# A change to a kernel

A Trainium2 kernel in raw Bass. Each change is traced through the code before it is run; then its result is given, and at the end why.

## The inputs

From the reference program:

~~~python
kernel_name = 'mk_adj_preln_d4_adj_r2_7f5823'
~~~

The reference program's inputs, by name, type and shape:

~~~text
x: float32 [4096, 128]
adj: float32 [4096, 4096]
L0_gnn_weight: float32 [128, 128]
L0_gnn_bias: float32 [128]
L1_gnn_beta: float32 [1]
L2_gnn_W: float32 [128, 128]
L2_gnn_b: float32 [128]
L3_gnn_kernels: float32 [2, 128, 64]
L3_gnn_att_kernels: float32 [2, 128]
~~~

## The kernel

This version passes the check below. Parts that the changes do not touch are left out, as marked.

~~~python
from contextlib import ExitStack
import concourse.bass as bass
from concourse import mybir
P = 128
F = 128
N = 4096
T = N // P
HEADS = 2
FH = F // HEADS
NB = 512
J = N // NB
GRID = P // HEADS
CHUNK = 4
# ... lines 14 to 20 stand in the diff
TINY = 1e-18
F32_MIN = -3.4028234663852886e38
F32_MAX = 3.4028234663852886e38
ALU = mybir.AluOpType
# ... lines 25 to 30 stand in the diff
U8 = mybir.dt.uint8
AX_X = mybir.AxisListType.X
RMAX = bass.bass_isa.ReduceOp.max
RADD = bass.bass_isa.ReduceOp.add
class Tally:
    def __init__(self, sem):
        self.sem, self.n = sem, 0
    def up(self, ins):
        ins.then_inc(self.sem, 1)
        self.n = self.n + 1
        return ins
    def wait(self, eng):
        eng.wait_ge(self.sem, self.n)
class looped:
    def __init__(self, eng, count, *tallies):
        self.eng, self.count, self.tallies = eng, count, tallies
    def __enter__(self):
        self.cm = self.eng.Fori(0, self.count)
        i = self.cm.__enter__()
        self.base = [t.n for t, _ in self.tallies]
        for (t, per), b in zip(self.tallies, self.base):
            t.n = i * per + b
        return i
    def __exit__(self, *exc):
        r = self.cm.__exit__(*exc)
        for (t, per), b in zip(self.tallies, self.base):
            t.n = b + self.count * per
        return r
def build(nc, x, adj_t, w0, b0, beta, w2t, b2, k3, att, out):
    with ExitStack() as ctx:
        def sb(name, shape, dt):
            return ctx.enter_context(nc.sbuf_tensor(name, shape, dt))
        sems = {}
        def sem(name):
            if name not in sems:
# ... lines 66 to 83 stand in the diff
        ring0 = view(41088, 8192, F32).rearrange("p (b c) -> p b c", c=NB)
        STAGES, TQ, NQ = 4, 4, 256
        stage = view(49408, 16384, F32).rearrange("p (s t n) -> p s t n", s=STAGES, n=NQ)
        key_diag = view(41088, 8192, BF16).rearrange("p (t k) -> p t k", k=P)
        slots = view(65792, 512, F32).rearrange("p (b k) -> p b k", b=2)
        keys = view(25728, 4096, F32).rearrange("p (i k) -> p i k", k=KEEP)
        tmp = [view(b, 4096, I32) for b in (0, 4096)]
        tri = view(8192, 512, F32)
        flag = view(8704, 128, F32)
        cnt = view(8832, 128, F32)
        seen = view(8960, 128, F32)
# ... lines 95 to 107 stand in the diff
        tp = view(32768, 16384, F32).rearrange("p (t f) -> p t f", f=F)
        dt_ = view(32768, 16384, F32)
        hp = view(32768, 16640, F32).rearrange("p (t c) -> p t c", c=130)
        gs2 = view(32768, 24704, BF16).rearrange("p (t c) -> p t c", c=SPLIT_W)
# ... lines 112 to 118 stand in the diff
        steps = view(23296, 256, F32).rearrange("p (i h) -> p i h", h=HEADS)
        parts = view(23552, 512, F32)
        rest = view(24064, 512, F32)
# ... lines 122 to 124 left out
        RING = 5
        work3 = [view(b, 4096, F32).rearrange("p (h n) -> p h n", h=HEADS)
                 for b in (16384, 20480, 24576, 28672, 69888)]
# ... lines 128 to 136 stand in the diff
        stats = small[:, 0:192].rearrange("p (i c) -> p i c", c=6)
        mv = small[:, 192:256].rearrange("p (i c) -> p i c", c=2)
        rstd = small[:, 256:288]
        degs = small[:, 288:320]
        degp = small[:, 320:352]
        none = small[:, 352:384]
        normp = small[:, 384:416]
        neg_eps_inv = rstd
        misc = small[:, 416:512]
        eps_col = misc[:, 0:1]
        beta_col = misc[:, 1:2]
        nbeta = misc[:, 2:3]
        rowmax = misc[:, 3:4]
        rinv = misc[:, 4:8]
        zero_col = misc[:, 8:9]
        rowmax2 = misc[:, 27:28]
        trange = misc[:, 9:17]
        tstep = misc[:, 17:19]
        tmin = misc[:, 19:21]
        rinv2 = misc[:, 21:25]
# ... lines 157 to 167 stand in the diff
        zmax = rest[:, 0:HEADS * T].rearrange("p (h i) -> p h i", h=HEADS)
        theta = b2s[:].rearrange("p (h k) -> p h k", h=HEADS)
        cp = view(32768, 16640, F32).rearrange("p (t h c) -> p t h c", h=HEADS, c=FH + 1)
        ps = ctx.enter_context(nc.psum_tensor("ps", [P, 8, NB], F32))
# ... lines 172 to 174 left out
        def spread(a, t, k=1):
# ... lines 176 to 178 left out
            return v[:, bass.ds(t, k), :].rearrange("f o p -> f (o p)")
        def spread4(a, g):
            return a.rearrange("f (p t) -> f t p", t=T)[:, bass.ds(g * 4, 4), :]
        def sums1(b, s):
# ... lines 183 to 189 stand in the diff
            eng.sem_inc(sem("waits_passed"), 1)
        def tile(a, i):
            return a[:, bass.ds(i, 1), :].rearrange("p o f -> p (o f)")
        def col(a, i):
            return a[:, bass.ds(i, 1)]
        def blk(a, j, w=NB):
            return a[:, bass.ds(j * w, w)]
# ... lines 197 to 205 stand in the diff
                for q in range(QT):
                    sp.wait_ge(sem("cast"), b * QT + q + 1)
                    sp.dma_start(stage[:, q % STAGES], adj_spread[:, q * TQ:(q + 1) * TQ, bass.ds(b * NQ, NQ)]
                                 ).then_inc(sem(f"adj_in{q % STAGES}"), 16)
            sp.wait_ge(sem("agg0_used"), 2 + T)
            with nc.allow_non_contiguous_dma(reason="one word per node, once"):
                sp.dma_start(deg_dram.rearrange("(i q) -> q i", q=P), degs).then_inc(sem("deg_out"), 16)
            sp.wait_ge(sem("deg_out"), 16)
            sp.dma_start(degp, deg_dram.rearrange("(p t) -> p t", p=P)).then_inc(sem("deg_in"), 16)
            for u in range(2):
                sp.wait_ge(sem(f"v_stored{u}"), 16 * (T // 2))
# ... lines 217 to 226 stand in the diff
            sp.wait_ge(sem("rowt"), 1)
            sp.dma_start(rows_dram.rearrange("r a h (i q) -> (a h i) r q", q=P), rowt).then_inc(sem("rows_out"), 16)
            sp.wait_ge(sem("rows_out"), 16)
            sp.wait_ge(sem("ones"), 4)
            for h in range(HEADS):
                sp.dma_start(moving[32 * h:32 * h + 3, :], rows_dram[:, 0, h, :]).then_inc(sem("rank_in"), 16)
                sp.dma_start(fixed[32 * h + 3:32 * h + 6, :], rows_dram[:, 1, h, :]).then_inc(sem("rank_in"), 16)
            sp.wait_ge(sem("x3"), 1)
            sp.dma_start(out_rows, xr).then_inc(sem("out_stored"), 16)
            sp.wait_ge(sem("out_stored"), 16)
        def moments(dve, c, src, tiles):
            c.wait(dve)
            for i in tiles:
                c.up(nc.vector.bn_stats(tile(stats, i), tile(src, i)))
        def dve_front(dve, c, tag, src, ring):
# ... lines 242 to 249 left out
            with dve.Fori(0, J // 2) as g2:
                for u in range(2):
                    dve.wait_ge(sem("yt" + tag), g2 * 2 + u + 1)
                    for k in range(4):
                        i = g2 * 8 + u * 4 + k
                        ins = nc.vector.tensor_scalar(ring[:, u, k * F:(k + 1) * F], tile(src, i),
                                                      tile(mv, i)[:, 0:1], col(rstd, i), ALU.subtract, ALU.mult)
                    ins.then_inc(sem("y" + tag), 1)
        def pe_front(pe, tag, ring):
            pe.sem_inc(sem("yt" + tag), 2)
# ... lines 260 to 266 left out
        def act_front(act, tag, dst):
            act.sem_inc(sem("ht" + tag), 2)
            act.wait_ge(sem("var" + tag), 1)
            nc.scalar.activation(rstd, mv[:, :, 1], ACT.Sqrt, bias=eps_col).then_inc(sem("std" + tag), 1)
            with act.Fori(0, J // 2) as g2:
                for u in range(2):
                    act.wait_ge(sem("yt" + tag), g2 * 2 + u + 3)
                    nc.scalar.activation(blk(dst, g2 * 2 + u), ps[:, u, :], ACT.Relu).then_inc(sem("ht" + tag), 1)
        def pe_features(pe, tag, h, w):
            pe.wait_ge(sem("ht" + tag), 2 + J)
            for g2 in range(J // 2):
                for u in range(2):
                    pe.wait_ge(sem("g_read" + tag), g2 * 2 + u + 1)
                    for k in range(4):
                        ins = nc.tensor.matmul(ps[:, 2 + u, k * F:(k + 1) * F], spread(h, g2 * 8 + u * 4 + k), w,
                                               start=True, stop=True)
                    ins.then_inc(sem("g" + tag), 1)
        def act_features(act, tag, ring, dst, scale):
            act.wait_ge(sem("y" + tag), J)
            act.sem_inc(sem("g_read" + tag), 2)
# ... lines 287 to 301 left out
        def dve_features(dve, c, tag, ring, dst):
            dve.sem_inc(sem("part3" + tag), 2)
            dve.wait_ge(sem("y" + tag), J)
            c.up(nc.vector.memset(dst[:, :, 3 * F], 1.0))
            with looped(dve, J // 2, (c, 4)) as g2:
                for u in range(2):
                    r = ring[:, u].rearrange("p (k f) -> p k f", f=F)
                    d = [dst[:, bass.ds(g2 * 8 + u * 4, 4), s * F:(s + 1) * F] for s in range(3)]
                    dve.wait_ge(sem("part1" + tag), g2 * 2 + u + 1)
                    c.up(nc.vector.tensor_tensor(r, r, d[0], ALU.subtract))
# ... lines 312 to 314 left out
                    nc.vector.tensor_tensor(d[2], r, d[1], ALU.subtract).then_inc(sem("part3" + tag), 1)
            c.wait(dve)
            dve.wait_ge(sem("part3" + tag), 2 + J)
            nc.vector.memset(zero_col, 0.0).then_inc(sem("split" + tag), 1)
        def pe_aggregate(pe, i, u, tag, src, width, credit_wait):
            pe.wait_ge(sem("agg" + tag + "_used"), credit_wait)
            for t in range(T):
                ins = nc.tensor.matmul(ps[:, u, 0:width], adj8[:, t, i * P:(i + 1) * P], src[:, t, 0:width],
# ... lines 323 to 325 left out
        def _(pool):
            nc.gpsimd.memset(ident[:], 0.0).then_inc(sem("id0"), 1)
            nc.gpsimd.iota(grid[:], [[1, GRID]], base=0, channel_multiplier=0,
                           allow_small_or_imprecise_dtypes=True).then_inc(sem("id0"), 1)
            pool.wait_ge(sem("id0"), 2)
            nc.gpsimd.affine_select(out=ident[:], in_=ident[:], compare_op=ALU.not_equal, fill=1.0, base=0,
                                    pattern=[[-1, P]], channel_multiplier=1).then_inc(sem("ident"), 1)
            nc.gpsimd.iota(key_col, [[0, 1]], base=P, channel_multiplier=1,
                           allow_small_or_imprecise_dtypes=True).then_inc(sem("key_col"), 1)
            with pool.Fori(0, T // 2) as b:
                for u in range(2):
                    pool.wait_ge(sem("v"), b * 2 + u + 1)
                    pool.dma_start(table[bass.ds((b * 2 + u) * P, P), :], vring[:, u, :]
                                   ).then_inc(sem(f"v_stored{u}"), 16)
            pool.wait_ge(sem("agg0"), T)
# ... lines 341 to 380 stand in the diff
                for t in range(T):
                    pool.wait_ge(sem("pv1"), j * T + t + 1)
                    nc.gpsimd.tensor_scalar(work[:, t % 4, :], inv_bc[:, j * NB:(j + 1) * NB], neg_eps_inv[:, t:t + 1], 1.0,
                                            ALU.mult, ALU.add).then_inc(sem("den1"), 1)
# ... lines 385 to 391 left out
            nc.gpsimd.partition_all_reduce(trange[:, 4:8], trange[:, 0:4], P, RMAX).then_inc(sem("trange_all"), 1)
        @block.scalar
        def _(act):
            act.sem_inc(sem("cast"), STAGES)
# ... lines 396 to 401 left out
            act_front(act, "0", ht0)
            act_features(act, "0", ring0, gs, None)
            casts0(QT // 2, QT)
            with act.Fori(1, QB) as b:
                for q in range(QT):
                    act.wait_ge(sem(f"adj_in{q % STAGES}"), b * (16 * (QT // STAGES)) + 16 * (q // STAGES) + 16)
                    nc.scalar.activation(adj_u8[:, q * TQ:(q + 1) * TQ, bass.ds(b * NQ, NQ)], stage[:, q % STAGES],
                                         ACT.Copy, scale=ONE8).then_inc(sem("cast"), 1)
            act.sem_inc(sem("vt"), 2)
            with act.Fori(0, J // 2) as g2:
                for u in range(2):
                    act.wait_ge(sem("vt_ps"), g2 * 2 + u + 1)
# ... lines 414 to 420 stand in the diff
                    act.wait_ge(sem("mask"), r * 2 + 2)
                    nc.scalar.activation(column[:], adj_u8[:, :, bass.ds(n, 1)].rearrange("p t o -> p (t o)"),
                                         ACT.Copy, scale=1.0 / ONE8).then_inc(sem("column"), 1)
            act_front(act, "1", ht)
            act.sem_inc(sem("hp"), 2)
            with act.Fori(0, J // 2) as g2:
                for u in range(2):
                    act.wait_ge(sem("hp_ps"), g2 * 2 + u + 1)
                    nc.scalar.activation(hp[:, bass.ds(g2 * 8 + u * 4, 4), 0:F],
# ... lines 430 to 433 left out
            act.sem_inc(sem("inv_bc"), 2)
            with act.Fori(0, J // 2) as g2:
# ... lines 436 to 441 left out
            with act.Fori(0, J) as j:
                with act.Fori(0, T // 4) as tt:
# ... lines 444 to 454 left out
            act.sem_inc(sem("cp"), 2)
            with act.Fori(0, T // 4) as g2:
                for u in range(2):
                    t0 = g2 * 4 + u * 2
                    act.wait_ge(sem("cp_ps"), g2 * 2 + u + 1)
                    src = ps[:, 2 + u, 0:2 * (F + 2)].rearrange("p (k f) -> p k f", f=F + 2)
# ... lines 461 to 494 left out
        @block.tensor
        def _(pe):
# ... lines 497 to 503 stand in the diff
                    if i % (NQ // P) == 0:
                        pe.wait_ge(sem("cast"), i // (NQ // P) * QT + STAGES + QT)
# ... lines 506 to 513 left out
            for i in range(T):
                for k in range(CHUNKS):
                    if i * CHUNKS + k >= 4:
                        pe.wait_ge(sem("ranked"), i * CHUNKS + k - 3)
# ... lines 518 to 520 left out
                                               key_diag[:, tt, :], start=True, stop=True)
                    ins.then_inc(sem("key_ps"), 1)
# ... lines 523 to 530 stand in the diff
                for u in range(2):
                    pe.wait_ge(sem("vt"), g2 * 2 + u + 1)
                    for k in range(4):
# ... lines 534 to 543 stand in the diff
                    for half in range(2):
                        pe.wait_ge(sem("mask_used"), r * 2 + half + 1)
                        for t in range(T // 2):
                            tt = half * (T // 2) + t
                            ins = nc.tensor.matmul(ps[:, 4 * half + t // 4, (t % 4) * P:(t % 4 + 1) * P],
                                                   column[:, tt:tt + 1].to_broadcast([P, P]), ident_bf[:],
                                                   start=True, stop=True)
                        ins.then_inc(sem("mask"), 1)
            pe.wait_ge(sem("pooled"), 1)
            for g2 in range(J // 2):
                for u in range(2):
                    pe.wait_ge(sem("x0"), g2 * 2 + u + 1)
                    for k in range(4):
                        ins = nc.tensor.transpose(ps[:, u, k * P:(k + 1) * P], blk(dt_, g2 * 8 + u * 4 + k, P), ident[:])
# ... lines 558 to 560 left out
            for g2 in range(J // 2):
                for u in range(2):
                    pe.wait_ge(sem("hp"), g2 * 2 + u + 1)
                    for k in range(4):
                        ins = nc.tensor.transpose(ps[:, 2 + u, k * F:(k + 1) * F], spread(ht, g2 * 8 + u * 4 + k), ident[:])
                    ins.then_inc(sem("hp_ps"), 1)
            pe.wait_ge(sem("inv"), 1)
            for g in range(J):
                pe.wait_ge(sem("inv_bc"), g + 1)
                for k in range(4):
                    ins = nc.tensor.matmul(ps[:, g % 2, k * P:(k + 1) * P],
                                           normp[:, g * 4 + k:g * 4 + k + 1].to_broadcast([P, P]), ident[:],
# ... lines 573 to 576 left out
            pe.sem_inc(sem("pv1"), 4)
# ... lines 578 to 623 left out
            for g in range(J):
# ... lines 625 to 631 left out
                ins.then_inc(sem("cnt"), 1)
# ... lines 633 to 672 left out
        def _(dve):
            c = Tally(sem("dve_chain"))
            c.up(nc.vector.memset(zero_col, 0.0))
            dve.wait_ge(sem("ident"), 1)
            c.up(nc.vector.tensor_copy(ident_bf[:], ident[:]))
# ... lines 678 to 683 left out
            for t in range(T):
                ins = nc.vector.tensor_scalar(key_diag[:, t, :], ident[:], key_col, float(2 ** t), ALU.mult, ALU.mult)
            ins.then_inc(sem("key_diag"), 1)
            dve.wait_ge(sem("w_in"), 16 * 6)
            dve.sem_inc(sem("agg0_used"), 2)
            m = Tally(sem("match_chain"))
            def add0(i, u, stored, step):
                v = vring[:, u, :]
                if step == 0:
                    dve.wait_ge(sem("agg0"), i + 1)
                    if stored is not None:
                        dve.wait_ge(sem(f"v_stored{u}"), stored)
                    c.up(nc.vector.tensor_reduce(v, ps[:, u, 0:3 * F].rearrange("p (s f) -> p f s", s=3), AX_X, ALU.add))
# ... lines 697 to 703 stand in the diff
            def keep(i, u, k):
                if k == 0:
                    wait_reg(dve, sem("ranked"), i * CHUNKS + CHUNKS)
                if k == 2 * (KEEP // 8) - 1:
# ... lines 708 to 717 left out
            def rank0(i, u, stored, first=False):
                for k in range(CHUNKS):
                    wait_reg(dve, sem("key_ps"), i * CHUNKS + k + 1)
                    nc.vector.max(slots[:, u, k * 8:(k + 1) * 8], ps[:, 4 + k % 4, :]).then_inc(sem("ranked"), 1)
# ... lines 722 to 727 left out
            with looped(dve, T // 2 - 1, (c, 4), (m, 4 * (KEEP // 8))) as b:
                rank0(b * 2 + 2, 0, b * 16 + 16)
                rank0(b * 2 + 3, 1, b * 16 + 16)
            for k in range(2 * (KEEP // 8)):
# ... lines 732 to 734 left out
            c.up(nc.vector.tensor_scalar(none, degs, 0.0, F32_MIN, ALU.is_equal, ALU.mult))
            allk = keys.rearrange("p i k -> p (i k)")
            f0 = tmp[0].bitcast(F32)
            c.wait(dve)
            c.up(nc.vector.tensor_scalar(f0, allk, 0.0, None, ALU.is_gt))
            c.wait(dve)
# ... lines 741 to 842 stand in the diff
                    dve.wait_ge(sem("pooled_ps"), g2 * 2 + u + 1)
                    four = pooled[:, bass.ds(g2 * 8 + u * 4, 4), :].rearrange("p k f -> p (k f)")
                    nc.vector.tensor_tensor(four, four, ps[:, u, :], ALU.max).then_inc(sem("x0"), 1)
                    dve.wait_ge(sem("x0"), g2 * 2 + u + 3)
                    for k in range(4):
                        i = g2 * 8 + u * 4 + k
                        ins = nc.vector.scalar_tensor_tensor(tile(xr, i), tile(pooled, i), col(none, i),
                                                             tile(xr, i), ALU.add, ALU.add)
# ... lines 851 to 856 left out
            for t in range(T):
                c.wait(dve)
                c.up(nc.vector.tensor_tensor_reduce(work[:, 3, 0:F], hp[:, t, 0:F], hp[:, t, 0:F], 1.0, 0.0,
                                                    ALU.mult, ALU.add, normp[:, t:t + 1]))
            c.wait(dve)
            nc.vector.memset(zero_col, 0.0).then_inc(sem("sumsq"), 1)
            c.up(nc.vector.tensor_scalar(nbeta, beta_col, -1.0, None, ALU.mult))
# ... lines 864 to 870 left out
            nc.vector.tensor_scalar(neg_eps_inv, normp, -COS_EPS, None, ALU.mult).then_inc(sem("neg_eps_inv"), 1)
            nc.vector.memset(zero_col, 0.0).then_inc(sem("inv"), 1)
            with dve.Fori(0, J // 2) as g2:
                for u in range(2):
                    dve.wait_ge(sem("inv_bc"), g2 * 2 + u + 3)
                    four = spread4(ht, g2 * 2 + u)
                    nc.vector.tensor_tensor(four, four, spread4(inv_bc, g2 * 2 + u), ALU.mult).then_inc(sem("unit"), 1)
            dve.sem_inc(sem("cos1"), 4)
            dve.sem_inc(sem("x1b"), 2)
            def four_tiles(j, tt):
                def cosines(u):
# ... lines 882 to 885 left out
                    nc.vector.tensor_tensor(w, w, ps[:, u, :], ALU.mult).then_inc(sem("cos1"), 1)
                def masked(u):
                    w = work[:, u, :]
                    dve.wait_ge(sem("exp1"), j * T + tt * 4 + u + 1)
                    nc.vector.tensor_tensor(w, w, adj_u8[:, bass.ds(tt * 4 + u, 1), bass.ds(j * NB, NB)].rearrange(
                        "p o n -> p (o n)"), ALU.mult).then_inc(sem("prob1"), 1)
# ... lines 892 to 930 left out
            nc.vector.memset(zero_col, 0.0).then_inc(sem("deg1"), 1)
# ... lines 932 to 936 left out
            nc.vector.memset(zero_col, 0.0).then_inc(sem("deg_inv"), 1)
# ... lines 938 to 949 left out
            nc.vector.memset(zero_col, 0.0).then_inc(sem("att"), 1)
            dve.sem_inc(sem("agg2_used"), 2)
# ... lines 952 to 974 left out
            nc.vector.tensor_scalar(trange[:, 2:4], trange[:, 2:4], -1.0, None, ALU.mult).then_inc(sem("trange"), 1)
# ... lines 976 to 992 left out
            nc.vector.memset(zero_col, 0.0).then_inc(sem("ind"), 1)
            for g in range(J):
                dve.wait_ge(sem("cnt"), g + 1)
# ... lines 996 to 998 left out
                nc.vector.tensor_reduce(steps[:, 4 * g:4 * g + 4, :], reach.rearrange("p (i h k) -> p i h k", i=4, h=HEADS),
                                        AX_X, ALU.add).then_inc(sem("reach"), 1)
# ... lines 1001 to 1027 left out
            def masked3(g):
# ... lines 1029 to 1031 left out
                nc.vector.scalar_tensor_tensor(w, w, F32_MAX, adj8[:, t:t + 1, j * NB:(j + 1) * NB].to_broadcast(
                    [P, HEADS, NB]), ALU.min, ALU.mult).then_inc(sem("prob3"), 1)
# ... lines 1034 to 1056 left out
            nc.vector.memset(zero_col, 0.0).then_inc(sem("x3"), 1)
# ... lines 1058 to 1081 left out
~~~

## The check

Each version is built for the chip and then run in the instruction-level simulator with its race detector on. The run must end, and the outputs must be finite and agree with the reference within bounds. A version can fail by a data race, a semaphore race, a deadlock, NaN or inf, wrong values, a read of memory that it has not written, or a refusal by the build. The simulator fills memory that was never written with NaN and refuses most reads of bytes that still belong to an earlier tile.

## Change 1, to the kernel above

~~~diff
--- before.py
+++ after.py
@@ -14,7 +14,12 @@
 CHUNKS = T // CHUNK
 KEEP = 32
 KEY0 = 134 * P
-GATHERS = 4
+HEAD = 8
+GROUPS = ((0, HEAD, T), (T - HEAD, 0, HEAD))
+CLASSES = KEEP // 2 + 2
+ROW = KEEP // 2 + 1
+SLOTS = 8
+BODY = 16
 ROOM = 60.0
 LN_EPS = 1e-5
 COS_EPS = 1e-7
@@ -25,6 +30,7 @@
 ACT = mybir.ActivationFunctionType
 F32 = mybir.dt.float32
 BF16 = mybir.dt.bfloat16
+I16 = mybir.dt.int16
 FP8 = mybir.dt.float8e4
 I32 = mybir.dt.int32
 U32 = mybir.dt.uint32
@@ -66,18 +72,20 @@
                 sems[name] = ctx.enter_context(nc.semaphore(name))
             return sems[name]
         rows_dram = nc.dram_tensor("score_rows", (3, 2, HEADS, N), BF16).ap()
-        list_dram = nc.dram_tensor("dense_rows", (2 * N, 1), I32).ap()
+        list_dram = nc.dram_tensor("sorted_lists", (N, ROW), I32).ap()
+        pool_dram = nc.dram_tensor("pooled_rows", (N, F), F32).ap()
         table = nc.dram_tensor("v_table", (N + 1, F), F32).ap()
         deg_dram = nc.dram_tensor("deg_rows", (N,), F32).ap()
         adj8 = sb("adj8", [P, T, N], FP8)
         ONE8 = 56.0
         adj_u8 = adj8[:].bitcast(U8)
-        arena = sb("arena", [P, 73984 // 4], F32)
+        arena = sb("arena", [P, 74000 // 4], F32)
         def view(at, nbytes, dt):
             v = arena[:, at // 4:(at + nbytes) // 4]
             return v if dt == F32 else v.bitcast(dt)
         SPLIT_W = 3 * F + 2
         CP_W = HEADS * (FH + 1)
+        HB = 4 * NB
         x0 = view(0, 16384, F32).rearrange("p (i f) -> p i f", f=F)
         ht0 = view(24704, 16384, F32)
         gs = view(0, 24704, BF16).rearrange("p (t c) -> p t c", c=SPLIT_W)
@@ -95,13 +103,26 @@
         pos = view(9088, 128, I32)
         posf = view(9216, 128, F32)
         ids = view(9344, 128, I32)
-        scan = view(9472, 512, F32).rearrange("p (b w i) -> p b w i", b=2, w=2)
-        tile_max = view(9984, 256, F32).rearrange("p (w i) -> p w i", w=2)
+        turns = view(9472, 128, I32)
+        order = view(9600, 128, F32)
+        ends = view(9728, 128, F32)
+        top = view(9856, 128, F32)
+        word_id = view(9984, 128, F32)
+        last = view(10112, 4, F32)
+        rows_out = view(10240, T * ROW * 4, I32).rearrange("p (i w) -> p i w", w=ROW)
+        turn_of = view(12416, 2048, F32)
+        passed = view(14464, 1024, BF16)
+        CELLS = CLASSES * T
+        spot = [CLASSES * g0 for g0, _, _ in GROUPS] + [CELLS]
+        member = view(16384, CELLS * 4, F32)
+        place = view(18688, CELLS * 4, F32)
         LIST_END = 16
         rows_list = view(0, 16384, I32)[0:1, :]
         pooled = view(16384, 16384, F32).rearrange("p (i f) -> p i f", f=F)
-        index = view(65792, 4096, I32).rearrange("p (i k) -> p i k", k=KEEP)
-        gathered = view(69888, 2048, F32).rearrange("p (s f) -> p s f", f=F)
+        index = view(65792, 4096, I32)
+        flat = view(65792, 4112, I32)
+        gathered = view(69904, SLOTS * 512, F32).rearrange("p (s f) -> p s f", f=F)
+        sorted_rows = view(69904, T * ROW * 4, I32).rearrange("p (i w) -> p i w", w=ROW)
         vring = view(24704, 1024, F32).rearrange("p (b f) -> p b f", b=2)
         xr = view(0, 16384, F32).rearrange("p (i f) -> p i f", f=F)
         ht = view(16384, 16384, F32)
@@ -112,7 +133,8 @@
         vt = view(49408, 16384, F32)
         inv_bc = view(49408, 16384, F32)
         work = view(65792, 8192, F32).rearrange("p (b c) -> p b c", c=NB)
-        junk = view(71936, 2048, U8)
+        w0s = view(66432, 512, F32)
+        b0s = view(66944, 512, F32)
         ind = view(16384, 4096, FP8).rearrange("p (t k) -> p t k", k=P)
         reach = view(20480, 2048, F32)
         rowt = view(22528, 768, BF16).rearrange("p (r q) -> p r q", r=3)
@@ -128,9 +150,7 @@
         flip = view(65792, 4096, F32).rearrange("p (h n) -> p h n", h=HEADS)
         ident = sb("ident", [P, P], F32)
         ident_bf = sb("ident_bf", [P, P], BF16)
-        w0s = sb("w0s", [P, F], F32)
         w2s = sb("w2s", [P, F], F32)
-        b0s = sb("b0s", [P, F], F32)
         b2s = sb("b2s", [P, F], F32)
         k3s = sb("k3s", [P, F + 2], F32)
         small = sb("small", [P, 512], F32)
@@ -157,11 +177,16 @@
         s_col = misc[:, 25:27]
         tneigh = sb("tneigh", [P, T * HEADS], F32)[:].rearrange("p (t h) -> p t h", h=HEADS)
         control = sb("control", [P, 4, T], I32)
-        index_now = sb("index_now", [P, GATHERS], I32)[:]
+        row_ids = control[:, 2, :]
+        turn_tile = sb("turn_tile", [P, N // SLOTS], I32)[0:1, :]
+        index_now = sb("index_now", [P, BODY], I32)[:]
+        rows_flip = small[0:T, 0:P].bitcast(I32)
+        ones_col = misc[:, 30:31]
         best = view(66304, 128, F32)
         key_col = misc[:, 28:29]
         minus_one = misc[:, 29:30]
         column = view(49152, 64, BF16)
+        ones_bf = view(49216, 64, BF16)[:, 0:1]
         grid = sb("grid", [P, GRID], F32)
         part_self = parts[:, 0:HEADS * T].rearrange("p (h i) -> p h i", h=HEADS)
         part_neigh = parts[:, HEADS * T:2 * HEADS * T].rearrange("p (h t) -> p h t", h=HEADS)
@@ -183,7 +208,6 @@
             return ps[:, 4 + 2 * b + s // 2, s % 2 * (NB // 2):(s % 2 + 1) * (NB // 2)]
         QB = N // NQ
         QT = T // TQ
-        HB = 4 * NB
         block = ctx.enter_context(nc.Block())
         def wait_reg(eng, s, value):
             eng.wait_ge(s, value)
@@ -197,9 +221,9 @@
         @block.sync
         def _(sp):
             sp.dma_start(x0, x_rows).then_inc(sem("x0_in"), 16)
-            for dst, src in ((w0s[:], w0), (w2s[:], w2t),
+            for dst, src in ((w0s, w0), (w2s[:], w2t),
                              (k3s[:, 0:F].rearrange("p (h f) -> p h f", h=HEADS), k3.rearrange("h d f -> d h f")),
-                             (b0s[:], b0.partition_broadcast(P)), (b2s[:], b2.partition_broadcast(P)),
+                             (b0s, b0.partition_broadcast(P)), (b2s[:], b2.partition_broadcast(P)),
                              (beta_col, beta.partition_broadcast(P))):
                 sp.dma_start(dst, src).then_inc(sem("w_in"), 16)
             with sp.Fori(0, QB) as b:
@@ -217,10 +241,19 @@
             sp.wait_ge(sem("key_ps"), CHUNKS * T)
             sp.dma_start(tp, table[0:N].rearrange("(p t) f -> p t f", p=P)).then_inc(sem("tp_in"), 16)
             sp.wait_ge(sem("row_put"), 16 * T)
-            sp.dma_start(rows_list, list_dram[0:N].rearrange("n o -> o n")).then_inc(sem("rows_in"), 16)
+            sp.dma_start(sorted_rows.rearrange("p i w -> p (i w)"),
+                         list_dram.rearrange("(q i) w -> q (i w)", q=P)).then_inc(sem("sorted_in"), 16)
+            sp.wait_ge(sem("rows_flip"), 1)
+            sp.wait_ge(sem("control"), 1)
+            far = sp.value_load(control[0:1, 1, 2:3], min_val=0, max_val=N - HEAD * P)
+            sp.dma_start(rows_list[:, 0:N - HEAD * P], rows_flip[0:T - HEAD, :]).then_inc(sem("far_in"), 16)
+            sp.wait_ge(sem("far_in"), 16)
+            sp.dma_start(rows_list[:, bass.ds(far, HEAD * P)], rows_flip[T - HEAD:T, :]).then_inc(sem("rows_in"), 16)
             sp.dma_start(xr[LIST_END:P], x_rows[LIST_END:P]).then_inc(sem("xr_in"), 16)
             sp.wait_ge(sem("pooled"), 1)
             sp.dma_start(xr[0:LIST_END], x_rows[0:LIST_END]).then_inc(sem("xr_in"), 16)
+            sp.wait_ge(sem("pool_put"), 16 * T)
+            sp.dma_start(pooled, pool_dram.rearrange("(i q) f -> q i f", q=P)).then_inc(sem("pooled_in"), 16)
             sp.wait_ge(sem("x1b"), 2 + J)
             sp.dma_start(work[:, 2, 0:HEADS * F], att.rearrange("h f -> (h f)").partition_broadcast(P)
                          ).then_inc(sem("att_in"), 16)
@@ -341,40 +374,41 @@
             nc.gpsimd.memset(tri, 0.0).then_inc(sem("tri0"), 1)
             pool.wait_ge(sem("tri0"), 1)
             pool.dma_start(table[N:N + 1, :], tri[0:1, :]).then_inc(sem("zero_row"), 16)
-            pool.dma_start(list_dram[0:N].rearrange("(p t) o -> p (t o)", p=P), tri[:, 0:T].bitcast(I32)
-                           ).then_inc(sem("zero_row"), 16)
-            pool.wait_ge(sem("zero_row"), 32)
-            nc.gpsimd.affine_select(out=tri, in_=tri, compare_op=ALU.is_ge, fill=1.0, base=0,
-                                    pattern=[[-1, P]], channel_multiplier=1).then_inc(sem("tri"), 1)
+            pool.wait_ge(sem("zero_row"), 16)
+            nc.gpsimd.affine_select(out=tri, in_=tri, compare_op=ALU.is_gt, fill=-1.0, base=0,
+                                    pattern=[[1, P]], channel_multiplier=-1).then_inc(sem("tri"), 1)
             nc.gpsimd.iota(ids, [[P, T]], base=0, channel_multiplier=1).then_inc(sem("ids"), 1)
-            pool.wait_ge(sem("flag"), 1)
-            nc.gpsimd.partition_all_reduce(tile_max[:, 0, :], seen, P, RMAX).then_inc(sem("tile_max"), 1)
-            nc.gpsimd.partition_all_reduce(tile_max[:, 1, :], flag, P, RADD).then_inc(sem("tile_max"), 1)
-            pool.wait_ge(sem("ids"), 1)
+            nc.gpsimd.iota(turn_of, [[1, N // SLOTS]], base=0, channel_multiplier=0,
+                           allow_small_or_imprecise_dtypes=True).then_inc(sem("turn_of"), 1)
+            pool.wait_ge(sem("rows_out"), 1)
             pool.wait_ge(sem("pos"), 1)
             for i in range(T):
                 pool.indirect_dma_start(list_dram, bass.IndirectOffsetOnAxis(pos[:, i:i + 1].bitcast(U32), 0),
-                                        ids[:, i:i + 1], None).then_inc(sem("row_put"), 16)
+                                        rows_out[:, i, :], None).then_inc(sem("row_put"), 16)
+            pool.wait_ge(sem("turns"), 1)
+            nc.gpsimd.partition_all_reduce(top, seen, P, RMAX).then_inc(sem("top"), 1)
             for u in range(2):
                 pool.wait_ge(sem(f"v_stored{u}"), 16 * (T // 2))
-            pool.wait_ge(sem("index"), 1)
+            pool.wait_ge(sem("flat"), 1)
             pool.wait_ge(sem("control"), 1)
-            with pool.Fori(0, T) as i:
-                turns = pool.value_load(control[0:1, 0, bass.ds(i, 1)], min_val=1, max_val=KEEP // GATHERS)
-                before = pool.value_load(control[0:1, 1, bass.ds(i, 1)], min_val=0, max_val=T * KEEP // GATHERS)
-                with pool.Fori(0, turns) as k:
-                    turn = before + k
-                    for half in range(2):
-                        h = GATHERS // 2
-                        pool.wait_ge(sem("used"), turn * GATHERS + half * h + h)
-                        nc.gpsimd.tensor_copy(index_now[:, half * h:(half + 1) * h],
-                                              index[:, bass.ds(i, 1), bass.ds(k * GATHERS + half * h, h)].rearrange(
-                                                  "p o k -> p (o k)")).then_inc(sem("index_now"), 1)
-                        wait_reg(pool, sem("index_now"), turn * 2 + half + 1)
-                        for s in range(half * h, (half + 1) * h):
-                            pool.indirect_dma_start(gathered[:, s, :], None, table,
-                                                    bass.IndirectOffsetOnAxis(index_now[:, s:s + 1].bitcast(U32), 0)
-                                                    ).then_inc(sem(f"gathered{s}"), 16)
+            rounds = pool.value_load(control[0:1, 1, 0:1], min_val=1, max_val=T * KEEP // BODY)
+            nc.gpsimd.tensor_copy(index_now[:, 0:4], flat[:, 0:4]).then_inc(sem("index_now"), 1)
+            with pool.Fori(0, rounds) as r:
+                for k in range(BODY // 4):
+                    nxt = (k + 1) % 4
+                    nc.gpsimd.tensor_copy(index_now[:, nxt * 4:nxt * 4 + 4], flat[:, bass.ds(r * BODY + (k + 1) * 4, 4)]
+                                          ).then_inc(sem("index_now"), 1)
+                    wait_reg(pool, sem("index_now"), r * 4 + k + 1)
+                    for s in range(k * 4, k * 4 + 4):
+                        wait_reg(pool, sem("used"), r * BODY + s + 1)
+                        pool.indirect_dma_start(gathered[:, s % SLOTS, :], None, table,
+                                                bass.IndirectOffsetOnAxis(index_now[:, s:s + 1].bitcast(U32), 0)
+                                                ).then_inc(sem(f"gathered{s % SLOTS}"), 16)
+            wait_reg(pool, sem("index_now"), rounds * (BODY // 4) + 1)
+            wait_reg(pool, sem("used"), rounds * BODY + SLOTS)
+            for i in range(T):
+                pool.indirect_dma_start(pool_dram, bass.IndirectOffsetOnAxis(row_ids[:, i:i + 1].bitcast(U32), 0),
+                                        pooled[:, i, :], None).then_inc(sem("pool_put"), 16)
             pool.wait_ge(sem("inv_bc"), 2 + J)
             pool.wait_ge(sem("neg_eps_inv"), 1)
             for j in range(J):
@@ -414,7 +448,7 @@
                     nc.scalar.activation(blk(vt, g2 * 2 + u), ps[:, u, :], ACT.Copy).then_inc(sem("vt"), 1)
             act.wait_ge(sem("rows_in"), 16)
             act.wait_ge(sem("control"), 1)
-            count = act.value_load(control[0:1, 2, T - 1:T], min_val=0, max_val=N)
+            count = act.value_load(control[0:1, 1, 1:2], min_val=0, max_val=N)
             with act.If(count > 0):
                 with act.Fori(0, count) as r:
                     n = act.value_load(rows_list[:, bass.ds(r, 1)], min_val=0, max_val=N - 1)
@@ -497,7 +531,7 @@
             pe.wait_ge(sem("ident"), 1)
             pe_front(pe, "0", ring0)
             pe.wait_ge(sem("w_in"), 16 * 6)
-            pe_features(pe, "0", ht0, w0s[:])
+            pe_features(pe, "0", ht0, w0s)
             pe.wait_ge(sem("split0"), 1)
             def aggregate0(i, t0, t1):
                 if t0 == 0:
@@ -523,8 +557,14 @@
                     if i + 1 < T:
                         aggregate0(i + 1, k * CHUNK, (k + 1) * CHUNK)
             pe.wait_ge(sem("tri"), 1)
-            pe.wait_ge(sem("flag"), 1)
-            nc.tensor.matmul(ps[:, 2, 0:T], tri, flag, start=True, stop=True).then_inc(sem("rank"), 1)
+            pe.wait_ge(sem("member"), 1)
+            pe.wait_ge(sem("ranked"), CHUNKS * T)
+            for g in range(2):
+                cells = member[:, spot[g]:spot[g + 1]]
+                nc.tensor.matmul(ps[:, 4 + g, 0:spot[g + 1] - spot[g]], ones_col.to_broadcast([P, P]), cells,
+                                 start=True, stop=True).then_inc(sem("totals"), 1)
+                nc.tensor.matmul(ps[:, 2 + g, 0:spot[g + 1] - spot[g]], tri, cells, start=True, stop=True
+                                 ).then_inc(sem("above"), 1)
             pe.wait_ge(sem("tp_in"), 16)
             pe.wait_ge(sem("agg0_used"), 2 + T)
             for g2 in range(J // 2):
@@ -534,10 +574,13 @@
                         ins = nc.tensor.transpose(ps[:, u, k * P:(k + 1) * P], tile(tp, g2 * 8 + u * 4 + k), ident[:])
                     ins.then_inc(sem("vt_ps"), 1)
             pe.wait_ge(sem("vt"), 2 + J)
+            pe.wait_ge(sem("word_id"), 1)
+            nc.tensor.transpose(ps[0:T, 2, 0:P], word_id, ident[:]).then_inc(sem("flip_ids"), 1)
+            pe.wait_ge(sem("passed"), 1)
+            nc.tensor.matmul(ps[:, 3, :], ones_bf[0:T, :].to_broadcast([T, P]), passed[0:T, :], start=True, stop=True).then_inc(sem("tiles_passed"), 1)
             pe.sem_inc(sem("mask"), 2)
             pe.wait_ge(sem("control"), 1)
-            pe.wait_ge(sem("ranked"), CHUNKS * T)
-            count = pe.value_load(control[0:1, 2, T - 1:T], min_val=0, max_val=N)
+            count = pe.value_load(control[0:1, 1, 1:2], min_val=0, max_val=N)
             with pe.If(count > 0):
                 with pe.Fori(0, count) as r:
                     pe.wait_ge(sem("column"), r + 1)
@@ -697,7 +740,7 @@
                     nc.vector.tensor_copy(col(degs, i), ps[:, u, 3 * F:3 * F + 1]).then_inc(sem("agg0_used"), 1)
                 elif step == 1:
                     c.wait(dve)
-                    c.up(nc.vector.tensor_tensor(v, v, b0s[:], ALU.add))
+                    c.up(nc.vector.tensor_tensor(v, v, b0s, ALU.add))
                 else:
                     c.wait(dve)
                     nc.vector.tensor_scalar(v, v, 0.0, None, ALU.max).then_inc(sem("v"), 1)
@@ -741,102 +784,153 @@
             c.up(nc.vector.tensor_reduce(cnt, f0.rearrange("p (i k) -> p i k", k=KEEP), AX_X, ALU.add))
             c.wait(dve)
             c.up(nc.vector.tensor_tensor(flag, cnt, degs, ALU.is_lt))
+            c.up(nc.vector.memset(ones_col, 1.0))
             c.wait(dve)
             c.up(nc.vector.tensor_tensor(seen, cnt, flag, ALU.mult))
             c.wait(dve)
-            nc.vector.tensor_tensor(seen, cnt, seen, ALU.subtract).then_inc(sem("flag"), 1)
-            flat = index.rearrange("p i k -> p (i k)")
-            c.up(nc.vector.tensor_scalar(flat, allk.bitcast(I32), 16, 7, ALU.logical_shift_right,
+            c.up(nc.vector.tensor_tensor(turns, cnt, seen, ALU.subtract))
+            c.wait(dve)
+            c.up(nc.vector.tensor_scalar(turns, turns, 1.0, None, ALU.add))
+            c.wait(dve)
+            c.up(nc.vector.tensor_scalar(turns, turns, 1, None, ALU.logical_shift_right))
+            c.wait(dve)
+            c.up(nc.vector.scalar_tensor_tensor(order, flag, -float(CLASSES - 1), turns, ALU.mult, ALU.subtract))
+            c.wait(dve)
+            c.up(nc.vector.tensor_scalar(order, order, float(CLASSES - 1), None, ALU.add))
+            c.wait(dve)
+            for g, (g0, i0, i1) in enumerate(GROUPS):
+                cells = member[:, spot[g]:spot[g + 1]].rearrange("p (k i) -> p k i", k=CLASSES)
+                ins = nc.vector.tensor_tensor(
+                    cells, order[:, i0:i1].unsqueeze(1).to_broadcast([P, CLASSES, i1 - i0]),
+                    grid[:, 0:CLASSES].unsqueeze(2).to_broadcast([P, CLASSES, i1 - i0]), ALU.is_equal)
+                if g == 0:
+                    c.up(ins)
+            ins.then_inc(sem("member"), 1)
+            c.up(nc.vector.tensor_scalar(index, allk.bitcast(I32), 16, 7, ALU.logical_shift_right,
                                          ALU.logical_shift_right))
             c.up(nc.vector.tensor_scalar(tmp[0], allk.bitcast(I32), 16, P - 1, ALU.logical_shift_right, ALU.bitwise_and))
             c.wait(dve)
+            for g, (g0, i0, i1) in enumerate(GROUPS):
+                dve.wait_ge(sem("totals"), g + 1)
+                c.up(nc.vector.tensor_tensor_scan(place[:, spot[g]:spot[g + 1]],
+                                                  zero_col.to_broadcast([P, spot[g + 1] - spot[g]]),
+                                                  ps[:, 4 + g, 0:spot[g + 1] - spot[g]], float(g0 * P), ALU.add, ALU.add))
+            c.wait(dve)
+            c.up(nc.vector.tensor_scalar(last, place[:, spot[1] + HEAD - 1:spot[1] + HEAD], -float(N - HEAD * P), None,
+                                         ALU.add))
+            c.up(nc.vector.tensor_copy(control[:, 1, 2:3], place[:, T - HEAD - 1:T - HEAD]))
+            c.wait(dve)
+            c.up(nc.vector.tensor_tensor(control[:, 1, 1:2], last, place[:, T - HEAD - 1:T - HEAD], ALU.add))
+            for g, (g0, i0, i1) in enumerate(GROUPS):
+                dve.wait_ge(sem("above"), g + 1)
+                where = place[:, spot[g]:spot[g + 1]]
+                c.wait(dve)
+                c.up(nc.vector.tensor_tensor(where, where, ps[:, 2 + g, 0:spot[g + 1] - spot[g]], ALU.add))
+            c.wait(dve)
+            c.up(nc.vector.tensor_tensor(place, place, member, ALU.mult))
+            c.wait(dve)
+            for g, (g0, i0, i1) in enumerate(GROUPS):
+                c.up(nc.vector.tensor_reduce(posf[:, i0:i1], place[:, spot[g]:spot[g + 1]].rearrange(
+                    "p (k i) -> p i k", k=CLASSES), AX_X, ALU.add))
+            c.wait(dve)
+            c.up(nc.vector.tensor_copy(pos, posf))
+            c.wait(dve)
+            c.up(nc.vector.tensor_scalar(ends.bitcast(I32), pos, P - 1, None, ALU.bitwise_and))
+            c.up(nc.vector.tensor_scalar(top.bitcast(I32), pos, 7, None, ALU.logical_shift_right))
+            c.wait(dve)
+            nc.vector.scalar_tensor_tensor(pos, ends.bitcast(I32), float(T), top.bitcast(I32), ALU.mult, ALU.add
+                                           ).then_inc(sem("pos"), 1)
             c.up(nc.vector.tensor_scalar(tmp[0], tmp[0], float(T), -float(KEY0 // P), ALU.mult, ALU.add))
             c.wait(dve)
-            c.up(nc.vector.tensor_tensor(flat, flat, tmp[0], ALU.add))
-            c.wait(dve)
-            c.up(nc.vector.tensor_scalar(tmp[1], flat, 0.0, float(N + KEY0 // P), ALU.is_lt, ALU.mult))
-            c.wait(dve)
-            nc.vector.tensor_tensor(flat, flat, tmp[1], ALU.add).then_inc(sem("index"), 1)
-            dve.wait_ge(sem("tile_max"), 2)
-            c.up(nc.vector.tensor_scalar(control[:, 0, :], tile_max[:, 0, :], float(GATHERS - 1), None, ALU.add))
-            c.wait(dve)
-            c.up(nc.vector.tensor_scalar(control[:, 0, :], control[:, 0, :], GATHERS.bit_length() - 1, None,
+            c.up(nc.vector.tensor_tensor(index, index, tmp[0], ALU.add))
+            c.wait(dve)
+            c.up(nc.vector.tensor_scalar(tmp[1], index, 0.0, float(N + KEY0 // P), ALU.is_lt, ALU.mult))
+            dve.wait_ge(sem("ids"), 1)
+            c.up(nc.vector.scalar_tensor_tensor(rows_out[:, :, KEEP // 2], turns, float(N), ids, ALU.mult, ALU.add))
+            c.wait(dve)
+            nc.vector.tensor_tensor(rows_out.bitcast(I16)[:, :, 0:KEEP], index.rearrange("p (i k) -> p i k", k=KEEP),
+                                    tmp[1].rearrange("p (i k) -> p i k", k=KEEP), ALU.add).then_inc(sem("rows_out"), 1)
+            c.up(nc.vector.memset(ones_bf, 1.0))
+            dve.wait_ge(sem("rows_out"), 1)
+            c.up(nc.vector.memset(flat, N))
+            dve.wait_ge(sem("sorted_in"), 16)
+            words = sorted_rows[:, :, KEEP // 2]
+            c.up(nc.vector.tensor_scalar(turns, words, N.bit_length() - 1, None, ALU.logical_shift_right))
+            c.up(nc.vector.tensor_scalar(row_ids, words, N - 1, None, ALU.bitwise_and))
+            c.wait(dve)
+            c.up(nc.vector.tensor_copy(word_id, row_ids))
+            nc.vector.tensor_copy(seen, turns).then_inc(sem("turns"), 1)
+            c.wait(dve)
+            nc.vector.memset(zero_col, 0.0).then_inc(sem("word_id"), 1)
+            dve.wait_ge(sem("top"), 1)
+            c.up(nc.vector.tensor_scalar(top, top, 1.0, None, ALU.max))
+            c.wait(dve)
+            c.up(nc.vector.tensor_tensor_scan(ends, zero_col.to_broadcast([P, T]), top, 0.0, ALU.add, ALU.add))
+            c.wait(dve)
+            c.up(nc.vector.tensor_tensor(posf, ends, top, ALU.subtract))
+            c.up(nc.vector.tensor_tensor(order[0:T, :], ends[0:T, :], ident[0:T, 0:T], ALU.mult))
+            c.up(nc.vector.tensor_scalar(turns[:, 0:1], ends[:, T - 1:T], float(BODY // 2 - 1), None, ALU.add))
+            c.wait(dve)
+            c.up(nc.vector.tensor_scalar(control[:, 0, :], posf, 2.0, None, ALU.mult))
+            c.up(nc.vector.tensor_reduce(last[0:T, :], order[0:T, :], AX_X, ALU.add))
+            c.up(nc.vector.tensor_scalar(control[:, 1, 0:1], turns[:, 0:1], (BODY // 2).bit_length() - 1, None,
                                          ALU.logical_shift_right))
-            c.wait(dve)
-            c.up(nc.vector.tensor_scalar(control[:, 0, :], control[:, 0, :], 1.0, None, ALU.max))
-            c.wait(dve)
-            c.up(nc.vector.tensor_copy(scan[:, 0, 0, :], control[:, 0, :]))
-            c.up(nc.vector.tensor_copy(scan[:, 0, 1, :], tile_max[:, 1, :]))
-            a, step = 0, 1
-            while step < T:
+            dve.wait_ge(sem("turn_of"), 1)
+            c.wait(dve)
+            nc.vector.tensor_scalar(passed[0:T, :], turn_of[0:T, :], last[0:T, :], None, ALU.is_ge).then_inc(sem("passed"), 1)
+            for i in range(T):
+                at = dve.value_load(control[0:1, 0, i:i + 1], min_val=0, max_val=(T - 1) * KEEP)
                 c.wait(dve)
-                c.up(nc.vector.tensor_copy(scan[:, 1 - a, :, 0:step], scan[:, a, :, 0:step]))
-                c.up(nc.vector.tensor_tensor(scan[:, 1 - a, :, step:T], scan[:, a, :, step:T], scan[:, a, :, 0:T - step],
-                                             ALU.add))
-                a, step = 1 - a, 2 * step
-            c.wait(dve)
-            c.up(nc.vector.tensor_copy(control[:, 3, :], scan[:, a, 0, :]))
-            c.up(nc.vector.tensor_tensor(control[:, 1, :], scan[:, a, 0, :], control[:, 0, :], ALU.subtract))
-            c.wait(dve)
-            nc.vector.tensor_copy(control[:, 2, :], scan[:, a, 1, :]).then_inc(sem("control"), 1)
-            c.up(nc.vector.tensor_tensor(posf, scan[:, a, 1, :], tile_max[:, 1, :], ALU.subtract))
-            dve.wait_ge(sem("rank"), 1)
-            c.wait(dve)
-            c.up(nc.vector.tensor_tensor(posf, posf, ps[:, 2, 0:T], ALU.add))
-            dve.wait_ge(sem("ids"), 1)
-            c.up(nc.vector.tensor_scalar(cnt, ids, float(N), None, ALU.add))
-            c.wait(dve)
-            c.up(nc.vector.tensor_tensor(posf, posf, cnt, ALU.subtract))
-            c.wait(dve)
-            c.up(nc.vector.tensor_tensor(posf, posf, flag, ALU.mult))
-            c.wait(dve)
-            nc.vector.tensor_tensor(pos, posf, cnt, ALU.add).then_inc(sem("pos"), 1)
+                c.up(nc.vector.tensor_copy(flat[:, bass.ds(at, KEEP)], sorted_rows.bitcast(I16)[:, i, 0:KEEP]))
+            c.wait(dve)
+            nc.vector.memset(zero_col, 0.0).then_inc(sem("flat"), 1)
+            dve.wait_ge(sem("flip_ids"), 1)
+            nc.vector.tensor_copy(rows_flip, ps[0:T, 2, 0:P]).then_inc(sem("rows_flip"), 1)
+            dve.wait_ge(sem("tiles_passed"), 1)
+            c.up(nc.vector.tensor_scalar(turn_tile, ps[0:1, 3, :], float(T - 1), None, ALU.min))
+            c.wait(dve)
+            nc.vector.memset(zero_col, 0.0).then_inc(sem("control"), 1)
             c.up(nc.vector.memset(pooled, 0.0))
             dve.wait_ge(sem("vt"), 2 + J)
             c.up(nc.vector.memset(dt_, 0.0))
             c.wait(dve)
             dve.sem_inc(sem("mask_used"), 2)
-            dve.sem_inc(sem("used"), GATHERS)
+            dve.sem_inc(sem("used"), SLOTS)
             dve.wait_ge(sem("rows_in"), 16)
-            dense = dve.value_load(control[0:1, 2, T - 1:T], min_val=0, max_val=N)
-            every = dve.value_load(control[0:1, 3, T - 1:T], min_val=1, max_val=T * KEEP // GATHERS)
+            dense = dve.value_load(control[0:1, 1, 1:2], min_val=0, max_val=N)
+            rounds = dve.value_load(control[0:1, 1, 0:1], min_val=1, max_val=T * KEEP // BODY)
             def dense_half(r, half):
                 if half:
                     dve.wait_ge(sem("mask_used"), r * 2 + 3)
                 wait_reg(dve, sem("mask"), r * 2 + half + 3)
-                nc.vector.tensor_tensor_reduce(junk, vt[:, half * HB:(half + 1) * HB],
-                                               ps[:, 4 * half:4 * half + 4, :].rearrange("p b n -> p (b n)"), 1.0,
+                shown = ps[:, 4 * half:4 * half + 4, :].rearrange("p b n -> p (b n)")
+                nc.vector.tensor_tensor_reduce(shown, vt[:, half * HB:(half + 1) * HB], shown, 1.0,
                                                rowmax if half else 0.0, ALU.mult, ALU.max,
                                                rowmax2 if half else rowmax).then_inc(sem("mask_used"), 1)
                 if half:
                     n = dve.value_load(rows_list[:, bass.ds(r, 1)], min_val=0, max_val=N - 1)
                     dve.wait_ge(sem("mask_used"), r * 2 + 4)
                     nc.vector.tensor_copy(col(dt_, n), rowmax2).then_inc(sem("row_max"), 1)
-            with dve.Fori(0, T) as i:
-                turns = dve.value_load(control[0:1, 0, bass.ds(i, 1)], min_val=1, max_val=KEEP // GATHERS)
-                before = dve.value_load(control[0:1, 1, bass.ds(i, 1)], min_val=0, max_val=T * KEEP // GATHERS)
-                with dve.Fori(0, turns) as k:
-                    turn = before + k
-                    r = turn >> 1
-                    for s in range(GATHERS):
-                        dve.wait_ge(sem(f"gathered{s}"), turn * 16 + 16)
-                        dve.wait_ge(sem("used"), turn * GATHERS + GATHERS + s)
-                        nc.vector.tensor_tensor(tile(pooled, i), tile(pooled, i), gathered[:, s, :], ALU.max
-                                                ).then_inc(sem("used"), 1)
-                        if s == GATHERS // 2 - 1:
-                            with dve.If(turn < dense * 2):
-                                with dve.If((turn & 1) < 1):
-                                    dense_half(r, 0)
-                                with dve.If((turn & 1) > 0):
-                                    dense_half(r, 1)
-            with dve.If(dense * 2 > every):
-                with dve.If((every & 1) > 0):
-                    dense_half(every >> 1, 1)
-                with dve.Fori((every + 1) >> 1, dense) as r:
-                    dense_half(r, 0)
-                    dense_half(r, 1)
+            with dve.Fori(0, rounds) as r:
+                for s in range(BODY):
+                    if s % 2 == 0:
+                        i = dve.value_load(turn_tile[:, bass.ds(r * (BODY // 2) + s // 2, 1)], min_val=0, max_val=T - 1)
+                    dve.wait_ge(sem(f"gathered{s % SLOTS}"), r * (BODY // SLOTS * 16) + s // SLOTS * 16 + 16)
+                    dve.wait_ge(sem("used"), r * BODY + SLOTS + s)
+                    nc.vector.tensor_tensor(tile(pooled, i), tile(pooled, i), gathered[:, s % SLOTS, :], ALU.max
+                                            ).then_inc(sem("used"), 1)
+                    if s % 4 == 3:
+                        n = r * (BODY // 4) + s // 4
+                        with dve.If(n < dense):
+                            dense_half(n, 0)
+                            dense_half(n, 1)
+            with dve.If(dense > rounds * (BODY // 4)):
+                with dve.Fori(rounds * (BODY // 4), dense) as n:
+                    dense_half(n, 0)
+                    dense_half(n, 1)
             nc.vector.memset(zero_col, 0.0).then_inc(sem("pooled"), 1)
             dve.wait_ge(sem("xr_in"), 32)
+            dve.wait_ge(sem("pooled_in"), 16)
             dve.sem_inc(sem("x0"), 2)
             with dve.Fori(0, J // 2) as g2:
                 for u in range(2):
~~~

### Trace

1. Hunks in order.
 - Constants: HEAD 8, GROUPS, CLASSES 18, ROW 17, SLOTS 8, BODY 16 replace GATHERS.
 - DRAM: `list_dram` becomes (4096, 17) and `pool_dram` is new. The arena grows to 74000 bytes.
 - Views: `turns`..`passed`, `member`, `place`, `flat`, `sorted_rows`, an 8-slot `gathered`; `w0s`/`b0s` move into the arena; `junk` goes.
 - Tensors: `turn_tile`, a 16-wide `index_now`, `rows_flip`, `ones_col`, `ones_bf`.
 - sync: loads the sorted list, builds `rows_list` in two DMAs, reloads `pooled`.
 - gpsimd: new `tri`, `turn_of`, row scatter, `top`, the gather loop, the `pool_put` scatter.
 - scalar and tensor: the dense count moves to `control[0:1, 1, 1:2]`; PSUM banks 2 to 5 carry totals/above, then 2 and 3 carry flip and tiles_passed.
 - vector: counting sort, `flat`, `turn_tile`, new pooling loop.

2. Space. Visible bytes per partition: adj8 131072, arena 74000, ident 512, ident_bf 256, w2s 512, b2s 512, k3s 520, small 2048, tneigh 256, control 512, turn_tile 2048, index_now 64, grid 256. The sum is 212568, against about 212,800, so about 230 bytes remain. Lines 122-124 and 172-174 are left out; the printed tensors fit.

3. Arena overlaps. `flat` ends at 65792+4112 = 69904, where `gathered` begins; that ends at 74000. `w0s` (66432) and `b0s` (66944) lie above `slots` (to 66304) and `best` (to 66432), and under `index`. `index` is written after the last `add0` on the same queue, while `w0s` feeds `pe_features`, which precedes every aggregate. `member` ends at 18688 and `place` at 20992, inside the old `gs`; the vector engine has waited on `agg0` for all tiles. Clear.

4. Does the sort give a permutation? A row that is not flagged gets order 17 - ceil(cnt/2), in 1..17; a flagged row gets turns 0 and order 0. `spot` = [0, 432, 576]; both widths fit a 512-word bank. `tri[p,f]` keeps 0 where f-p > 0, else -1, so the matmul yields minus the count of p >= f. The inclusive scan plus that is the cell's start plus the count of earlier partitions. Group bases are 0 and 3072. Every position 0..4095 occurs once, so all of `list_dram` is written before `sorted_in`, which waits for `row_put` 16*T.

5. Layout. `pos` becomes (pos & 127)*32 + (pos >> 7), and the load `"(q i) w -> q (i w)"` places position 128i+q at [q, i]. Word 16 holds turns*4096+id, at most 69631. The int16 part holds up to 4096. Both decode exactly.

6. Is `zero_col` a hazard? `memset(zero_col, 0.0).then_inc(sem("word_id"), 1)` precedes a scan reading it. Between them stands the `top` max instruction, followed by `c.wait(dve)`. The Trainium skill calls VectorE's queue strict FIFO and says one intervening DVE op removed the stale read, so the waited completion lies behind the memset.

7. PSUM. Totals and above go to banks 4, 2, 5, 3, each waited by count before the vector read. Flip uses bank 2 only after `word_id`, which follows the `above` reads. tiles_passed uses bank 3. The dense masks write banks 0-3 then 4-7 after `control`, which follows both evacuations, and `vt` 2+J frees banks 0 and 1. `shown` is read and written in place: one PSUM input, fp32 output, `vt` from SBUF; this is legal.

8. Is there a wait cycle? sync: `tp_in`, `row_put`, `sorted_in`, then `rows_flip`. vector: `sorted_in`, `top` (from pool after `turns`), `passed`, `flip_ids`, `tiles_passed`, `control`. tensor: `vt`, `word_id`, `passed`. Each depends only on earlier ones. `tp_in` needs stores that pool issued before its `row_put` work. No cycle.

9. Dense list. `far` is the group 0 dense count, at most 3072. The first DMA fills 0..3071; after `far_in` the second puts group 1's 1024 ids at `far`, ending at 4096 at most. `rows_list` covers partition 0 of `turn_of`, `passed` and `rows_out`, whose readers finish before `control`. The shapes are [1, 3072] from [24, 128] and [1, 1024] from [8, 128]: equal element counts with differing ranks of extent. The Trainium skill does not say whether the builder refuses that; it stays a residual risk.

10. `flat`. It is filled with N, then tile i is copied at 2*(exclusive sum), in order, so a later tile overwrites the surplus. The largest `at` is 992, ending at 1024. The prefetch reaches 63*16+16+4 = 1028 words, exactly the view. Padding beyond the last tile holds N or a neighbour of tile 31's own rows, and `turn_tile` is clamped to 31, so the maxima stay right.

11. Gather loop, by hand. `used` starts at 8. Gather n waits n+1: n=0 passes; n=8 needs 9, meaning use 0 is done. DVE for n=8 waits gathered0 >= 32. With r=1, s=0 it waits 48. The end value is rounds*16+8, which pool awaits before scattering `pooled`.

12. Is `index_now` overwritten under a gather? At k=0 of round r block 1 is rewritten; pool has waited `used` r*16, so gathers through r*16-9 = (r-1)*16+7 are consumed, exactly block 1's last. At k=3 block 0 is rewritten after `used` r*16+12, covering r*16+3. Tight, but ordered. The read of block k waits r*4+k+1, its own copy.

13. Dense work. `n < dense` is met every fourth gather and the tail starts at rounds*4. For r=0, mask waits are 3 and 4, mask_used waits 3 and 4; PE's r=1 half 0 waits 3. The counts agree.

14. Reload. `pool_put` 16*T precedes the `pooled` DMA, and DVE waits `pooled_in` before `xr`. Rows return in node order (i q), matching `ids`. `rows_flip` shares `stats`; DVE passes `rows_in` before later moments.

15. Registers: DVE unrolls 32 loads of `at` and 8 of `i`. How the builder holds them is not shown, so no verdict rests on it.

16. Weighing. No printed line breaks an order, bound or value. The riskiest new access is the rewriting of `index_now`, closed by `wait_reg(pool, sem("used"), r * BODY + s + 1)`. What remains is a possible build refusal over the reshaping DMAs, registers or space. The forecast is a pass.

Verdict before the run: it passes the check (chance of passing: 73 in 100).

### Result

The version failed with a semaphore race.

~~~text
SemaphoreRace: SP (I-170) waits for semaphore $127 rows_out >= 16, which can be met part-way through SP (I-168) (incremented it to 17): on hardware the wait may pass before all of it has landed.
~~~

## Trying a fix

The message names SP's wait on `rows_out` for 16 and SP's increment, I-168, which took the count to 17. The store of `rowt` into `rows_dram` adds 16, and the following `sp.wait_ge(sem("rows_out"), 16)` should mean that all of it has landed. Names map to one semaphore through `sems`. The change gave the same name to the sorted-list words: the vector write of `rows_out` adds 1, long before this store. The count therefore starts at 1, 15 of the DMA's 16 partial increments make 16, and the reload into `moving` and `fixed` may start early. No trace step checked the names. The sorted-list event needs its own semaphore at its one producer and two waiters. Raising SP's wait to 17 would also count correctly, but would leave two unrelated events coupled. The other printed new semaphore names collide with no printed old one.

~~~diff
--- before.py
+++ after.py
@@ -381,5 +381,5 @@
             nc.gpsimd.iota(turn_of, [[1, N // SLOTS]], base=0, channel_multiplier=0,
                            allow_small_or_imprecise_dtypes=True).then_inc(sem("turn_of"), 1)
-            pool.wait_ge(sem("rows_out"), 1)
+            pool.wait_ge(sem("list_words"), 1)
             pool.wait_ge(sem("pos"), 1)
             for i in range(T):
@@ -850,7 +850,7 @@
             c.wait(dve)
             nc.vector.tensor_tensor(rows_out.bitcast(I16)[:, :, 0:KEEP], index.rearrange("p (i k) -> p i k", k=KEEP),
-                                    tmp[1].rearrange("p (i k) -> p i k", k=KEEP), ALU.add).then_inc(sem("rows_out"), 1)
+                                    tmp[1].rearrange("p (i k) -> p i k", k=KEEP), ALU.add).then_inc(sem("list_words"), 1)
             c.up(nc.vector.memset(ones_bf, 1.0))
-            dve.wait_ge(sem("rows_out"), 1)
+            dve.wait_ge(sem("list_words"), 1)
             c.up(nc.vector.memset(flat, N))
             dve.wait_ge(sem("sorted_in"), 16)
~~~

With `list_words` raised once by the vector write and awaited by pool and vector, `rows_out` again starts at 0 at SP's store, so 16 means the whole store. No wait count or buffer changes. The patch takes one more semaphore; the message's $127 suggests room below 256, though left-out lines likely allocate some too. A second fault in the attention or ranking part that this race hid is the main remaining risk. A pass is likely. Chance of passing: 88 in 100.

The patched version passed the check.

The run confirms that moving the sorted-list event to `list_words` ends the semaphore race; the patched version was not run on a chip. The patch cures the fault: SP's wait for 16 again counts only its own DMA. It adds no order, keeps the whole change and gives up no overlap, only one more semaphore. The printed lines show no other place to mend. The remark about what left-out lines allocate is a guess, marked likely.

## Why change 1 failed

The Trainium skill's DMA page states the deciding rule: only the full 16 means that all data landed, because each participating engine posts its own +1. Before the change the store was the only printed source of increments, so its wait asked for exactly that. A chip can be harmed: the `rank_in` loads read `rows_dram` after that wait, with only the wait on `ones` between, and could take bytes not yet landed (not run).

The trace in hindsight. Step 8 looked only for cycles, and the counts in steps 11 to 14 covered other semaphores. Whether a new semaphore string already had an owner was not checked, although the lookup `if name not in sems:` and SP's two later lines are printed.

Step 1 did not list `rows_out` as a semaphore name that the change uses, and step 16's claim that no printed line breaks an order is false. The recounted sums in steps 2 and 12 hold: 212568 bytes, and uses through r*16+3 before block 0 is rewritten. The trace named no second fault, and the patched version showed none; the remaining doubt about a build refusal did not come true.

To carry over. When a change adds increments to semaphores looked up by a string, search the whole kernel for each string and add up all increments. A stray +1 ahead of a DMA's 16 lets a wait for 16 pass with one engine's share still missing.
